# A change to a kernel

A Trainium2 kernel in raw Bass. Each change is traced through the code before it is run; then its result is given, and at the end why.

## The inputs

From the reference program:

~~~python
kernel_name = 'mk_audio_tower_d1_tok_audfeat256_r4_673788'
~~~

The reference program's inputs, by name, type and shape:

~~~text
x: float32 [64, 256, 64]
L0_tok_W_qry: float32 [64, 64]
L0_tok_W_key: float32 [64, 64]
L0_tok_v: float32 [64]
L0_tok_b: float32 [64]
L0_attn_WQ: float32 [64, 512]
L0_attn_WK: float32 [64, 512]
L0_attn_WV: float32 [64, 512]
L0_attn_Wout: float32 [512, 64]
L0_attn_bout: float32 [64]
L0_ffn_Wg: float32 [8, 64]
L0_ffn_bg: float32 [8]
L0_ffn_W1: float32 [8, 256, 64]
L0_ffn_b1: float32 [8, 256]
L0_ffn_W2: float32 [8, 64, 256]
L0_ffn_b2: float32 [8, 64]
~~~

## The kernel

This version passes the check below. Parts that the changes do not touch are left out, as marked.

~~~python
import concourse.bass as bass
import concourse.mybir as mybir
import numpy as np
from contextlib import ExitStack
F32 = mybir.dt.float32
BF16 = mybir.dt.bfloat16
I32 = mybir.dt.int32
ALU = mybir.AluOpType
ACT = mybir.ActivationFunctionType
AX = mybir.AxisListType
BATCH, LENGTH, C = 64, 256, 64
WIN = 9
TOKENS = LENGTH - WIN + 1
HALF = TOKENS // 2
PAIR = 2 * TOKENS
HEADS, HP = 8, 4
EXPERTS, HID = 8, 256
EP = EXPERTS // 2
PAIRS = BATCH // 2
QUARTER = 63
PADDED = 4 * QUARTER
EPS = 1e-5
ATTN_SCALE = float(np.float32(1.0) / np.sqrt(np.float32(8.0)).astype(np.float32))
RSQRT_GUESS = 0x5F3759DF
PE_STEPS = [
# ... lines 26 to 34 left out
LAG = {step: lag for step, lag, _, _ in PE_STEPS}
BANK = {step: bank for step, _, bank, _ in PE_STEPS}
PLACE = {step: n for n, (step, _, _, _) in enumerate(PE_STEPS)}
TURNS = PAIRS + 6
def bank_users():
    last, before = {}, {}
    for turn in range(TURNS):
        for step, lag, bank, banks in PE_STEPS:
            p = turn - lag
            if 0 <= p < PAIRS:
                before[step, p] = []
                for b in range(bank, bank + banks):
                    if b in last and last[b] not in before[step, p]:
                        before[step, p].append(last[b])
                    last[b] = (step, p)
    return before
def latest(*steps):
    return max(steps, key=lambda step: (LAG[step], PLACE[step]))
CONSTS = {}
# ... lines 54 to 59 left out
CONST_COLS = _at
CONST_KEPT = CONSTS["vplace"][0]
def hi_half(ap):
    return ap.bitcast(BF16).rearrange("p (n two) -> p n two", two=2)[:, :, 1]
def audio_tower(nc, io):
    ctx = ExitStack()
    with ctx:
        def sb(name, shape, dt=F32):
            return ctx.enter_context(nc.sbuf_tensor(name, shape, dt))
        def sem(name):
            return ctx.enter_context(nc.semaphore(name))
# ... lines 71 to 86 left out
        kq = sb("kq", [128, 2, 264])
        tanh = sb("tanh", [128, WIN, PADDED])
        sc = sb("sc", [128, 128])
        smax = sb("smax", [QUARTER, 8])
        sexp = sb("sexp", [QUARTER, 8, WIN])
        ssum = sb("ssum", [QUARTER, 8])
        srec = sb("srec", [QUARTER, 8])
        sn = sb("sn", [128, 4, 3, 32])
        wt = sb("wt", [128, PADDED])
        band = sb("band", [128, 2, 2, 128])
        ht = sb("ht", [128, 3, TOKENS])
# ... lines 98 to 125 left out
        psum = ctx.enter_context(nc.psum_tensor("psum", [128, 8, 512], F32))
        filled = {step: sem(f"filled_{step}") for step, _, _, _ in PE_STEPS}
        drained = {step: sem(f"drained_{step}") for step, _, _, _ in PE_STEPS}
        before = bank_users()
        seen = {}
        def hold(eng, signal, value):
            if value > seen.get((eng, signal.name), 0):
                eng.wait_ge(signal, value)
                seen[eng, signal.name] = value
        def until_filled(eng, step, p):
            hold(eng, filled[step], p + 1)
        def until_drained(eng, step, p):
            hold(eng, drained[step], p + 1)
        def bank_of(step):
            return psum[:, BANK[step], :]
        def banks_of(step):
            return psum[:, BANK[step]:BANK[step] + 2, :]
        def cst(name, rows=128):
            a, b = CONSTS[name]
            return const[0:rows, a:b]
        ident = cst("ident")
        wq_in = prob[0:64, 0, 0:512]
# ... lines 148 to 154 left out
        w1_in = hid[0:C, 0:3, :, :].rearrange("p a b n -> p (a b n)")[:, 0:EXPERTS * HID]
        zeroed = sem("zeroed")
        loaded = sem("loaded")
        late_loaded = sem("late_loaded")
        w_mapped_pe = sem("w_mapped_pe")
        w_mapped = sem("w_mapped")
        x_loaded = [sem("x_loaded0"), sem("x_loaded1")]
        xt_loaded = [sem("xt_loaded0"), sem("xt_loaded1")]
        t_summed = sem("t_summed")
        tanh_done = sem("tanh_done")
        s_exped = sem("s_exped")
        s_normed = sem("s_normed")
        n_ready = sem("n_ready")
        den_loaded = [sem("den_loaded0"), sem("den_loaded1")]
        den_inverted = sem("den_inverted")
        first_loaded = sem("first_loaded")
        m_stored = [sem("m_stored0"), sem("m_stored1")]
        n2_ready = sem("n2_ready")
        gate_shifted = sem("gate_shifted")
        gate_exped = sem("gate_exped")
        comb_ready = sem("comb_ready")
        y_summed = sem("y_summed")
        out_ready = sem("out_ready")
        out_stored = [sem("out_stored0"), sem("out_stored1")]
        dve_step = sem("dve_step")
        xt_v = io["xT"].rearrange("(j b) c l -> j (b c) l", b=2)
        x_v = io["x"].rearrange("(j b) (lt p) c -> j p (b lt) c", b=2, p=128)
        out_v = io["out"].rearrange("(j b) (half r) c -> j r (b half) c", b=2, r=HALF)
        block = ctx.enter_context(nc.Block())
        EARLY_LOADS, LATE_LOADS, FIRST_LOADS = 10, 8, 5
        spare = [b for b in range(8) if b not in (BANK["kq"], BANK["hn"])]
        def stage(turn, lag, step, *what):
            p = turn - lag
            if 0 <= p < PAIRS:
                step(p, *what)
        @block.sync
        def _(sp):
            sp.dma_start(const[:, :], io["const"][:, 0:CONST_KEPT]).then_inc(first_loaded, 16)
            sp.wait_ge(zeroed, 1)
            for w, name in ((key_w, "W_key"), (qry_w, "W_qry")):
                for b in range(2):
                    sp.dma_start(w[64 * b:64 * b + 64, 64 * b:64 * b + 64], io[name]).then_inc(first_loaded, 16)
            sp.wait_ge(zeroed, 2)
            def set_up():
                loads = [(wo_in, io["Wout"].rearrange("(h p) c -> p h c", p=128)),
                         (w1[C - 1:C, :, :], io["b1"][0:1]), (w1[2 * C - 1:2 * C, :, :], io["b1"][1:2]),
                         (o_bias[0:64, :], io["bout"]), (o_bias[64:128, :], io["bout"]),
                         (w2[:, :, :], io["W2T"]), (b2[:, :], io["b2T"]), (g_w[C - 1:C, :], io["bg"])]
                for to, of in loads:
                    sp.dma_start(to, of).then_inc(late_loaded, 16)
                assert len(loads) == LATE_LOADS
            def load_columns(p):
                until_filled(sp, "kq", p - 2)
                sp.dma_start(xt[:, p % 2, 0:LENGTH], xt_v[p]).then_inc(xt_loaded[p % 2], 16)
            def load_rows(p):
                until_filled(sp, "agg", p - 2)
                sp.dma_start(xin[:, p % 2, :, :, :].rearrange("p b lt c -> p (b lt) c"), x_v[p]
                             ).then_inc(x_loaded[p % 2], 16)
            def maxima(p):
                until_drained(sp, "mt", p)
                sp.dma_start(g[C - 1:128:C, p % 2, :, :], mneg[:, :]).then_inc(m_stored[p % 2], 16)
            def denominators(p):
                hold(sp, den_inverted, p)
                for i in range(4):
                    until_drained(sp, f"av{i}", p)
                sp.dma_start(den[:, :], ut[C - 1:128:C, p % 2, :, :, :]).then_inc(den_loaded[p % 2], 16)
            def store(p):
                sp.wait_ge(out_ready, 2 * (p + 1))
                sp.dma_start(out_v[p], res[:, p % 2, :, :, :].rearrange("r b half c -> r (b half) c")
                             ).then_inc(out_stored[p % 2], 16)
# ... lines 225 to 232 left out
            for n in range(2):
                sp.wait_ge(out_stored[n], 16 * (PAIRS // 2))
        @block.gpsimd
        def _(pool):
            steps = [0]
            def link(ins):
                steps[0] += 1
                ins.then_inc(y_summed, 1)
                pool.wait_ge(y_summed, steps[0])
            def expert_sum(p, half):
                hold(pool, out_stored[p % 2], 16 * (p // 2))
                until_drained(pool, f"yn{half}", p)
                q = yw[:, half]
                for width in (4, 2, 1):
                    link(nc.gpsimd.tensor_tensor(q[:, :, 0:width, :], q[:, :, 0:width, :],
                                                 q[:, :, width:2 * width, :], ALU.add))
                nc.gpsimd.tensor_tensor(res[:, p % 2, :, half, :], q[:, :, 0, :],
                                        h2[:, p % 3, 2 * half:2 * half + 2, :], ALU.add).then_inc(out_ready, 1)
            def query_plus_key(p):
                until_filled(pool, "sc", p - 1)
                until_drained(pool, "kq", p)
                rows = PADDED // WIN
                q = kq[:, 1, 0:PADDED].rearrange("p (a e) -> p a e", e=WIN)
                k = kq[:, 0, 0:PADDED + WIN].rearrange("p (a e) -> p a e", e=WIN)
                for r in range(WIN):
                    t = tanh[:, r, :].rearrange("p (a e) -> p a e", e=WIN)
                    last = nc.gpsimd.tensor_tensor(t[:, :, 0:r + 1], q[:, :, 0:r + 1],
                                                   k[:, 0:rows, r:r + 1].broadcast_to([128, rows, r + 1]),
                                                   ALU.add)
                    if r < WIN - 1:
                        nc.gpsimd.tensor_tensor(t[:, :, r + 1:WIN], q[:, :, r + 1:WIN],
                                                k[:, 1:rows + 1, r:r + 1].broadcast_to([128, rows, WIN - 1 - r]),
                                                ALU.add)
                last.then_inc(t_summed, 1)
            for turn in range(TURNS):
                stage(turn, 5, expert_sum, 1)
                stage(turn, 0, query_plus_key)
                stage(turn, 4, expert_sum, 0)
        @block.scalar
        def _(act):
            def relu(p, e):
                until_filled(act, f"l2_{(e // 2 + 2) % 4}", p if e >= 4 else p - 1)
                until_filled(act, f"l1_{e}", p)
                nc.scalar.activation(hid[:, e % 4, :, :], banks_of(f"l1_{e}")[:, :, 0:PAIR], ACT.Relu
                                     ).then_inc(drained[f"l1_{e}"], 1)
            def expert_out(p, ep):
                until_filled(act, latest("yn0", "yn1"), p - 1)
                until_filled(act, f"l2_{ep}", p)
                nc.scalar.activation(yt[:, ep, :], bank_of(f"l2_{ep}")[:, 0:PAIR], ACT.Identity,
                                     bias=b2[:, ep:ep + 1]).then_inc(drained[f"l2_{ep}"], 1)
            def scores_exp(p, i):
                until_filled(act, f"av{(i // 2 + 2) % 4}", p if i >= 4 else p - 1)
                until_filled(act, f"s{i}", p)
                nc.scalar.activation(prob[0:HALF, i % 4, :].rearrange("p (k n) -> p k n", k=2),
                                     banks_of(f"s{i}")[0:HALF, :, 0:PAIR], ACT.Exp).then_inc(drained[f"s{i}"], 1)
            def attn_sums(p, i):
                until_drained(act, f"rb{i // 2}", p - 2)
                until_filled(act, f"av{i}", p)
                nc.scalar.activation(ut[:, p % 2, i // 2, 2 * (i % 2):2 * (i % 2) + 2, :],
                                     bank_of(f"av{i}")[:, 0:PAIR].rearrange("p (k n) -> p k n", k=2), ACT.Copy
                                     ).then_inc(drained[f"av{i}"], 1)
            def window_exp(p):
                until_drained(act, "scn", p)
                nc.scalar.activation(sexp[:, :, :], sexp[:, :, :], ACT.Exp).then_inc(s_exped, 1)
            def h2_rows(p):
                hold(act, out_ready, 2 * (p - 2))
                until_filled(act, "h2n", p)
                nc.scalar.activation(h2[:, p % 3, :, :].rearrange("p q c -> p (q c)"),
                                     bank_of("h2n")[0:HALF, 0:4 * C], ACT.Copy).then_inc(drained["h2n"], 1)
            def norm1_cols(p):
                until_filled(act, latest("g0", "g1", *[f"s{i}" for i in range(8)], *[f"mx{i}" for i in range(8)]), p - 2)
                until_filled(act, "nst", p)
                nc.scalar.activation(nst[:, p % 2, :], bank_of("nst")[:, 0:PAIR], ACT.Copy
                                     ).then_inc(drained["nst"], 1)
            def norm2_cols(p):
                until_filled(act, latest("gate", *[f"l1_{e}" for e in range(EXPERTS)]), p - 2)
                until_filled(act, "n2st", p)
                nc.scalar.activation(n2st[:, p % 2, :], bank_of("n2st")[:, 0:PAIR], ACT.Copy
                                     ).then_inc(drained["n2st"], 1)
            def gate_exp(p):
                act.wait_ge(gate_shifted, p + 1)
                nc.scalar.activation(gexp[:, :, :], gexp[:, :, :], ACT.Exp).then_inc(gate_exped, 1)
            def gram_out(p, i):
                until_filled(act, latest(*[f"s{n}" for n in range(8) if n // 2 % 2 == i],
                                         *[f"mx{n}" for n in range(4 * i, 4 * i + 4)]), p - 2)
                until_filled(act, f"g{i}", p)
                nc.scalar.activation(g[:, p % 2, 2 * i:2 * i + 2, :], banks_of(f"g{i}")[:, :, 0:PAIR], ACT.Copy
                                     ).then_inc(drained[f"g{i}"], 1)
            def window_tanh(p):
                act.wait_ge(t_summed, p + 1)
                t = tanh[:, :, :].rearrange("p r w -> p (r w)")
                nc.scalar.activation(t, t, ACT.Tanh, bias=tok_b[:, :]).then_inc(tanh_done, 1)
            def maxima(p):
                hold(act, m_stored[(p + 1) % 2], 16 * ((p + 1) // 2))
                until_filled(act, "mt", p)
                nc.scalar.activation(mneg[:, :], bank_of("mt")[0:16, 0:TOKENS], ACT.Copy, scale=-1.0
                                     ).then_inc(drained["mt"], 1)
            def set_up_products():
                act.wait_ge(late_loaded, 16 * LATE_LOADS)
                act.wait_ge(w_mapped_pe, 2)
                for par in range(2):
                    nc.scalar.activation(a_w[:, :, par, :],
                                         psum[:, spare[par], 0:HP * C].rearrange("p (h c) -> p h c", h=HP),
                                         ACT.Copy, scale=ATTN_SCALE)
                for par in range(2):
                    last = nc.scalar.activation(o_w[64 * par:64 * par + 64, :, :].rearrange("p h c -> p (h c)"),
                                                psum[64 * par:64 * par + 64, spare[2 + par], 0:HP * C], ACT.Copy)
                last.then_inc(w_mapped, 1)
            loads = [(wq_in, io["WQ"]), (wk_in, io["WK"]), (wv_in, io["WV"]), (w1_in, io["W1T"]), (g_in, io["WgT"]),
                     (tok_b[0:64, :], io["b"]), (tok_b[64:128, :], io["b"]),
                     (tok_v[0:64, :], io["v"]), (tok_v[64:128, :], io["v"]),
                     (vplace[:, :, :], io["const"][:, CONST_KEPT:].rearrange("p (r m) -> p r m", m=32))]
            for to, of in loads:
                act.dma_start(to, of).then_inc(loaded, 16)
            assert len(loads) == EARLY_LOADS
            act.wait_ge(loaded, 16 * EARLY_LOADS)
            for turn in range(TURNS):
                stage(turn, 1, window_exp)
# ... lines 351 to 383 left out
                stage(turn, 3, relu, 1)
        @block.vector
        def _(dve):
            V = nc.vector
            steps, marks = [0], {}
            def mark(ins, *of):
                steps[0] += 1
                ins.then_inc(dve_step, 1)
                marks[of] = steps[0]
            def after(*of):
                hold(dve, dve_step, marks[of])
            def link(ins):
                mark(ins, "link")
                after("link")
            V.memset(key_w[:, :], 0.0)
            V.memset(qry_w[:, :], 0.0).then_inc(zeroed, 1)
            for t in (wt[:, :], rden[:, :], xt[:, :, LENGTH:264], kq[:, :, :], sc[:, :], sn[:, :, :, :]):
                V.memset(t, 0.0)
            for o in (1, 2):
                V.memset(n2[:, :, o * C - 1:o * C], 1.0)
                last = V.memset(nn[:, :, :, o * C - 1:o * C], 1.0)
            last.then_inc(zeroed, 1)
            dve.wait_ge(zeroed, 2)
            dve.wait_ge(first_loaded, 16 * FIRST_LOADS)
            def set_up():
                dve.wait_ge(loaded, 16 * EARLY_LOADS)
                of = cst("pick").rearrange("p (k par o) -> p k par o", par=2, o=1)
                V.tensor_copy(pick[:, :, :].rearrange("p k (par c) -> p k par c", par=2),
                              of.broadcast_to([128, 8, 2, C]))
                V.tensor_scalar(vplace[:, :, :], vplace[:, :, :], tok_v[:, 0:1], None,
                                ALU.mult).then_inc(w_mapped, 1)
                dve.wait_ge(w_mapped_pe, 1)
                V.tensor_copy(g_w[0:C - 1, :], psum[0:C - 1, spare[4], 0:EXPERTS])
                for c in range(2):
                    rows = slice(64 * c, 64 * c + C - 1)
                    for k in range(2):
                        V.tensor_copy(w1[rows, 4 * k:4 * k + 4, :].rearrange("p e n -> p (e n)"),
                                      psum[rows, spare[2 + k], :])
                V.tensor_copy(wq_map[:, :, :, :], psum[:, spare[0], 0:HP * C]
                              .rearrange("p (h o c) -> p h o c", h=HP, o=1).broadcast_to([128, HP, 2, C]))
                V.tensor_copy(wkv_map[:, :, :, :].rearrange("p k h c -> p (k h c)"), psum[:, spare[1], 0:2 * HP * C]
                              ).then_inc(w_mapped, 1)
            def centred(s, src, c):
                link(V.tensor_reduce(s[:, 0, :], src, AX.X, ALU.add))
                link(V.tensor_scalar(s[:, 1, :], s[:, 0, :], -1.0 / C, None, ALU.mult))
                return V.tensor_tensor(c, src, s[:, 1, :].rearrange("p (q o) -> p q o", o=1)
                                       .broadcast_to([HALF, 4, C]), ALU.add)
            def variance(s, c, q):
                link(V.tensor_tensor(q, c, c, ALU.mult))
                link(V.tensor_reduce(s[:, 2, :], q, AX.X, ALU.add))
                link(V.tensor_scalar(s[:, 2, :], s[:, 2, :], 1.0 / C, EPS, ALU.mult, ALU.add))
                v, y = s[:, 2, :], s[:, 3, :]
                link(V.tensor_single_scalar(y.bitcast(I32), v.bitcast(I32), 1, ALU.logical_shift_right))
                return V.tensor_scalar(y.bitcast(I32), y.bitcast(I32), -1.0, float(RSQRT_GUESS), ALU.mult, ALU.add)
            def normal_rows(s, c, to):
                v, y, t = s[:, 2, :], s[:, 3, :], s[:, 4, :]
                for _ in range(3):
                    link(V.scalar_tensor_tensor(t, y, -0.5, y, ALU.mult, ALU.mult))
                    link(V.tensor_tensor(t, t, v, ALU.mult))
                    link(V.scalar_tensor_tensor(y, t, 1.5, y, ALU.add, ALU.mult))
                twice = [HALF, 4, 2, C - 1]
                return V.tensor_tensor(to.rearrange("p q (o c) -> p q o c", o=2)[:, :, :, 0:C - 1],
                                       c[:, :, 0:C - 1].rearrange("p q (o c) -> p q o c", o=1).broadcast_to(twice),
                                       y.rearrange("p (q o z) -> p q o z", o=1, z=1).broadcast_to(twice), ALU.mult)
            def invert(p):
                until_filled(dve, latest("rb0", "rb1"), p - 1)
                dve.wait_ge(den_loaded[p % 2], 16 * (p // 2 + 1))
                link(V.reciprocal(rden[0:16, :], den[:, :]))
                for n in range(2):
                    whole = rden[32 * n:32 * n + 16, :]
                    ins = V.tensor_tensor(rden[32 * n + 32:32 * n + 48, :], whole, hi_half(whole), ALU.subtract)
                    if n == 0:
                        link(ins)
                ins.then_inc(den_inverted, 1)
            def normalise(p, b):
                until_filled(dve, "op", p - 1)
                until_filled(dve, f"rb{b}", p)
                V.tensor_tensor(utn[:, b, :, :].rearrange("p (k r) s -> p k (r s)", k=2),
                                banks_of(f"rb{b}")[:, :, 0:PAIR],
                                ut[:, p % 2, b, :, :].rearrange("p (k r) s -> p k (r s)", k=2), ALU.mult
                                ).then_inc(drained[f"rb{b}"], 1)
            def weigh(p, half):
                hold(dve, comb_ready, p + 1)
                hold(dve, out_ready, 2 * p)
                until_filled(dve, f"yn{half}", p)
                V.tensor_tensor(yw[:, half].rearrange("p q e c -> p (q e) c"),
                                banks_of(f"yn{half}")[0:HALF].rearrange("p k (e c) -> p (k e) c", c=C),
                                comb[:, p % 2, 2 * half:2 * half + 2, :].rearrange("p q (e o) -> p (q e) o", o=1)
                                .broadcast_to([HALF, 16, C]), ALU.mult).then_inc(drained[f"yn{half}"], 1)
            def row_max(p, i):
                four, b, st = i // 4, i // 2 % 2, i % 2
                until_filled(dve, "mt", p - 1)
                until_filled(dve, f"mx{i}", p)
                V.tensor_reduce(mx[:, st, :, 2 * four:2 * four + 2, b],
                                banks_of(f"mx{i}")[:, :, 0:PAIR].rearrange("p r (k s) -> p r k s", k=2),
                                AX.X, ALU.max).then_inc(drained[f"mx{i}"], 1)
            def score_rows(p):
                until_filled(dve, "scn", p - 1)
                until_filled(dve, "sc", p)
                V.tensor_copy(sc[:, 0:QUARTER], bank_of("sc")[:, 0:QUARTER]).then_inc(drained["sc"], 1)
            def softmax_shift(p):
                until_filled(dve, "scn", p)
                s = (bank_of("scn")[0:QUARTER, 0:128].rearrange("p (j m) -> p j m", m=32)[:, :, 0:2 * WIN]
                     .rearrange("p j (b r) -> p j b r", b=2))
                link(V.tensor_reduce(smax[:, :].rearrange("p (j b) -> p j b", b=2), s, AX.X, ALU.max))
                V.tensor_tensor(sexp[:, :, :].rearrange("p (j b) r -> p j b r", b=2), s,
                                smax[:, :].rearrange("p (j b o) -> p j b o", b=2, o=1)
                                .broadcast_to([QUARTER, 4, 2, WIN]), ALU.subtract).then_inc(drained["scn"], 1)
            def softmax_norm(p):
                dve.wait_ge(s_exped, p + 1)
                link(V.tensor_reduce(ssum[:, :], sexp[:, :, :], AX.X, ALU.add))
                link(V.reciprocal(srec[:, :], ssum[:, :]))
                until_filled(dve, "et", p - 1)
                link(V.tensor_tensor(sn[0:QUARTER, :, 0, 0:2 * WIN].rearrange("p j (b r) -> p j b r", b=2),
                                     sexp[:, :, :].rearrange("p (j b) r -> p j b r", b=2),
                                     srec[:, :].rearrange("p (j b o) -> p j b o", b=2, o=1)
                                     .broadcast_to([QUARTER, 4, 2, WIN]), ALU.mult))
                high = sn[0:QUARTER, :, :, :].bitcast(BF16).rearrange("p j n (m two) -> p j n m two", two=2)
                for n in range(2):
                    ins = V.tensor_tensor(sn[0:QUARTER, :, n + 1, 0:2 * WIN], sn[0:QUARTER, :, n, 0:2 * WIN],
                                          high[:, :, n, 0:2 * WIN, 1], ALU.subtract)
                    if n == 0:
                        link(ins)
                ins.then_inc(s_normed, 1)
            def window_weights(p):
                until_filled(dve, "rp", p - 1)
                until_filled(dve, "et", p)
                V.tensor_copy(wt[0:96, :], bank_of("et")[0:96, 0:PADDED]).then_inc(drained["et"], 1)
            def band_weights(p):
                until_filled(dve, "agg", p - 1)
                until_filled(dve, "rp", p)
                V.tensor_tensor(band[:, :, :, :].rearrange("p b t w -> p b (t w)"),
                                bank_of("rp").rearrange("p (b w) -> p b w", b=2),
                                cst("band").rearrange("p (o w) -> p o w", o=1).broadcast_to([128, 2, 256]),
                                ALU.mult).then_inc(drained["rp"], 1)
            def window_out(p):
                until_drained(dve, "op", p - 3)
                until_filled(dve, "agg", p)
                V.tensor_copy(ht[:, p % 3, :], bank_of("agg")[:, 0:TOKENS]).then_inc(drained["agg"], 1)
            def centre1(p):
                hold(dve, n_ready, p)
                until_filled(dve, "hn", p)
                centred(stat[:, 0], bank_of("hn")[0:HALF, 0:4 * C].rearrange("p (q c) -> p q c", c=C), cen[:, 0]
                        ).then_inc(drained["hn"], 1)
            def variance1(p):
                until_drained(dve, "hn", p)
                mark(variance(stat[:, 0], cen[:, 0], sqr[:, 0]), "variance1", p)
            def norm1(p):
                after("variance1", p)
                until_filled(dve, latest("nst", "av0", "av1", "av2", "av3"), p - 2)
                normal_rows(stat[:, 0], cen[:, 0], nn[:, p % 2]).then_inc(n_ready, 1)
            def residual(p):
                until_filled(dve, "h2n", p - 1)
                until_filled(dve, "op", p)
                V.scalar_tensor_tensor(h2t[:, :], bank_of("op")[:, 0:TOKENS], o_bias[:, 0:1], ht[:, p % 3, :],
                                       ALU.add, ALU.add).then_inc(drained["op"], 1)
            def centre2(p):
                hold(dve, n2_ready, p)
                until_drained(dve, "h2n", p)
                mark(centred(stat[:, 1], h2[:, p % 3], cen[:, 1]), "centre2", p)
            def variance2(p):
                after("centre2", p)
                mark(variance(stat[:, 1], cen[:, 1], sqr[:, 1]), "variance2", p)
            def norm2(p):
                after("variance2", p)
                until_filled(dve, "n2st", p - 1)
                normal_rows(stat[:, 1], cen[:, 1], n2[:, :, :]).then_inc(n2_ready, 1)
            def gate_scores(p):
                hold(dve, comb_ready, p)
                until_filled(dve, "gate", p)
                V.tensor_copy(lg[:, :, :].rearrange("p q e -> p (q e)"), bank_of("gate")[0:HALF, 0:4 * EXPERTS]
                              ).then_inc(drained["gate"], 1)
                until_drained(dve, "gate", p)
                link(V.tensor_reduce(gmax[:, :], lg[:, :, :], AX.X, ALU.max))
                V.tensor_tensor(gexp[:, :, :], lg[:, :, :], gmax[:, :].rearrange("p (q o) -> p q o", o=1)
                                .broadcast_to([HALF, 4, EXPERTS]), ALU.subtract).then_inc(gate_shifted, 1)
            def gate_ranks(p):
                every = [HALF, 4, EXPERTS, EXPERTS]
                link(V.tensor_tensor(beats[:, :, :, :],
                                     lg[:, :, :].rearrange("p q (o e) -> p q o e", o=1).broadcast_to(every),
                                     lg[:, :, :].rearrange("p q (e o) -> p q e o", o=1).broadcast_to(every),
                                     ALU.is_ge))
                link(V.tensor_tensor(duel[:, :, :, :].rearrange("p q e f -> p q (e f)"),
                                     beats[:, :, :, :].rearrange("p q e f -> p q (e f)"),
                                     cst("lower", HALF).rearrange("p (o e) -> p o e", o=1)
                                     .broadcast_to([HALF, 4, EXPERTS * EXPERTS]), ALU.mult))
                link(V.tensor_tensor(beats[:, :, :, :], duel[:, :, :, :],
                                     duel[:, :, :, :].rearrange("p q e f -> p q f e"), ALU.subtract))
                link(V.tensor_reduce(rank[:, :, :], beats[:, :, :, :], AX.X, ALU.add))
                mark(V.tensor_tensor(rank[:, :, :], rank[:, :, :],
                                     cst("rankmax", HALF).rearrange("p (o e) -> p o e", o=1)
                                     .broadcast_to([HALF, 4, EXPERTS]), ALU.is_lt), "ranks", p)
            def gate_weights(p):
                after("ranks", p)
                dve.wait_ge(gate_exped, p + 1)
                link(V.tensor_tensor(rank[:, :, :], rank[:, :, :], gexp[:, :, :], ALU.mult))
                link(V.tensor_reduce(gmax[:, :], rank[:, :, :], AX.X, ALU.add))
                link(V.reciprocal(gmax[:, :], gmax[:, :]))
                V.tensor_tensor(comb[:, p % 2], rank[:, :, :], gmax[:, :].rearrange("p (q o) -> p q o", o=1)
                                .broadcast_to([HALF, 4, EXPERTS]), ALU.mult).then_inc(comb_ready, 1)
            def keys_queries(p):
                hold(dve, t_summed, p)
                until_filled(dve, "kq", p)
                V.tensor_copy(kq[:, :, 0:LENGTH], bank_of("kq").rearrange("p (k n) -> p k n", k=2)
                              ).then_inc(drained["kq"], 1)
            for turn in range(TURNS):
                stage(turn, 2, centre1)
# ... lines 591 to 617 left out
                stage(turn, 3, invert)
                stage(turn, 1, window_out)
                stage(turn, 3, normalise, 0)
                stage(turn, 3, normalise, 1)
        @block.tensor
        def _(pe):
            mm = nc.tensor.matmul
            pe.wait_ge(zeroed, 2)
            pe.wait_ge(first_loaded, 16 * FIRST_LOADS)
            def set_up():
                pe.wait_ge(loaded, 16 * EARLY_LOADS)
                tmap = cst("tmap", 64)
                mm(psum[0:64, spare[4], 0:EXPERTS], tmap, g_in, start=True, stop=True)
                of = w1_in.rearrange("p (e c n) -> p e c n", e=EXPERTS, c=2)
                for c in range(2):
                    for k in range(4):
                        mm(psum[64 * c:64 * c + 64, spare[2 + k // 2], k % 2 * 256:k % 2 * 256 + 256], tmap,
                           of[:, 2 * k:2 * k + 2, c, :], start=True, stop=True)
                for k, w in enumerate((wq_in, wk_in, wv_in)):
                    for hp in range(HP):
                        at = hp * C if k == 0 else ((k - 1) * HP + hp) * C
                        last = mm(psum[:, spare[min(k, 1)], at:at + C], w[:, 128 * hp:128 * hp + 128], tmap,
                                  start=True, stop=True)
                last.then_inc(w_mapped_pe, 1)
                pe.wait_ge(w_mapped, 2)
            def set_up_products():
                pe.wait_ge(late_loaded, 16 * LATE_LOADS)
                for par in range(2):
                    r = slice(64 * par, 64 * par + 64)
                    for hp in range(HP):
                        at = slice(hp * C, hp * C + C)
                        mm(psum[:, spare[par], at], wq_map[r, hp].rearrange("p o c -> p (o c)"), wkv_map[r, 0, hp],
                           start=True, stop=True)
                        last = mm(psum[r, spare[2 + par], at], wkv_map[r, 1, hp], wo_in[r, hp, :],
                                  start=True, stop=True)
                last.then_inc(w_mapped_pe, 1)
                pe.wait_ge(w_mapped, 3)
            def flip(out, of):
                rows = of.shape[0]
                return nc.tensor.transpose(out, of, ident[0:rows, 0:rows])
            def free(step, p):
                for other, q in before[step, p]:
                    until_drained(pe, other, q)
            def ln_cols(q):
                at = (q % 2) * TOKENS + (q // 2) * HALF
                return slice(at, at + HALF)
            def layer1(p, e):
                free(f"l1_{e}", p)
                until_drained(pe, "n2st", p)
                for c in range(2):
                    at = slice(64 * c, 64 * c + 64)
                    last = mm(banks_of(f"l1_{e}")[:, c, 0:PAIR], w1[at, e, :], n2st[at, p % 2, :],
                              start=True, stop=True)
                last.then_inc(filled[f"l1_{e}"], 1)
            def score(p, i):
                b, four, tt = i // 4, i // 2 % 2, i % 2
                keys = slice(b * TOKENS + tt * HALF, b * TOKENS + (tt + 1) * HALF)
                free(f"s{i}", p)
                hold(pe, m_stored[p % 2], 16 * (p // 2 + 1))
                for par in range(2):
                    rows = slice(64 * par, 64 * par + 64)
                    last = mm(banks_of(f"s{i}")[0:HALF, par, 0:PAIR], nst[rows, p % 2, keys],
                              g[rows, p % 2, 2 * four:2 * four + 2, b * TOKENS:(b + 1) * TOKENS],
                              start=True, stop=True)
                last.then_inc(filled[f"s{i}"], 1)
            def gram(p, i):
                free(f"g{i}", p)
                until_drained(pe, "nst", p)
                for k in range(2):
                    rows = slice(64 * k, 64 * k + 64)
                    last = mm(banks_of(f"g{i}")[:, k, 0:PAIR], a_w[rows, 2 * i + k, :, :].rearrange("p r c -> p (r c)"),
                              nst[rows, p % 2, :], start=True, stop=True)
                last.then_inc(filled[f"g{i}"], 1)
            def row_max(p, i):
                four, b, st = i // 4, i // 2 % 2, i % 2
                free(f"mx{i}", p)
                until_drained(pe, f"g{four}", p)
                at = b * TOKENS + st * (TOKENS - 128)
                for k in range(2):
                    for par in range(2):
                        rows = slice(64 * par, 64 * par + 64)
                        last = mm(banks_of(f"mx{i}")[:, par, TOKENS * k:TOKENS * k + TOKENS],
                                  hi_half(g[rows, p % 2, 2 * four + k, at:at + 128]),
                                  hi_half(nst[rows, p % 2, b * TOKENS:(b + 1) * TOKENS]), start=True, stop=True)
                last.then_inc(filled[f"mx{i}"], 1)
            def gate(p):
                free("gate", p)
                until_drained(pe, "n2st", p)
                for q in range(4):
                    last = mm(bank_of("gate")[0:HALF, EXPERTS * q:EXPERTS * q + EXPERTS], n2st[0:C, p % 2, ln_cols(q)],
                              g_w[:, :], start=True, stop=True)
                last.then_inc(filled["gate"], 1)
            def layer2(p, ep):
                free(f"l2_{ep}", p)
                for e in (2 * ep, 2 * ep + 1):
                    until_drained(pe, f"l1_{e}", p)
                for c in range(2):
                    for par in range(2):
                        e = 2 * ep + par
                        last = mm(bank_of(f"l2_{ep}")[64 * par:64 * par + 64, 0:PAIR], w2[:, 2 * e + c, :],
                                  hid[:, e % 4, c, :], start=(c == 0), stop=(c == 1))
                last.then_inc(filled[f"l2_{ep}"], 1)
            def attend_sum(p, i):
                b = i // 2
                free(f"av{i}", p)
                for tt in range(2):
                    until_drained(pe, f"s{2 * i + tt}", p)
                for tt in range(2):
                    for par in range(2):
                        last = mm(bank_of(f"av{i}")[64 * par:64 * par + 64, 0:PAIR], nn[:, p % 2, 2 * tt + b, 0:C],
                                  prob[0:HALF, (2 * i + tt) % 4, par * PAIR:(par + 1) * PAIR],
                                  start=(tt == 0), stop=(tt == 1))
                last.then_inc(filled[f"av{i}"], 1)
            def window_sum(p):
                free("agg", p)
                pe.wait_ge(x_loaded[p % 2], 16 * (p // 2 + 1))
                until_drained(pe, "rp", p)
                for lt in range(2):
                    w0 = lt * (TOKENS - 128)
                    for b in range(2):
                        last = mm(bank_of("agg")[64 * b:64 * b + 64, w0:w0 + 128], xin[:, p % 2, b, lt, :],
                                  band[:, b, lt, :], start=(lt == 0), stop=(lt == 1), skip_group_check=True)
                last.then_inc(filled["agg"], 1)
            def project(p):
                free("op", p)
                for b in range(2):
                    until_drained(pe, f"rb{b}", p)
                for hp in range(HP):
                    for b in range(2):
                        last = mm(bank_of("op")[64 * b:64 * b + 64, 0:TOKENS], o_w[:, hp, :],
                                  utn[:, b, hp, :], start=(hp == 0), stop=(hp == HP - 1))
                last.then_inc(filled["op"], 1)
            def window_scores(p):
                free("sc", p)
                pe.wait_ge(tanh_done, p + 1)
                for r in range(WIN):
                    for qt in range(4):
                        last = mm(bank_of("sc")[32 * qt:32 * qt + 32, 0:QUARTER], vplace[:, r, :],
                                  tanh[:, r, QUARTER * qt:QUARTER * (qt + 1)], start=(r == 0), stop=(r == WIN - 1))
                last.then_inc(filled["sc"], 1)
            def window_rows(p):
                free("scn", p)
                until_drained(pe, "sc", p)
                flip(bank_of("scn")[:, 0:128], sc[:, :]).then_inc(filled["scn"], 1)
            def window_weights(p):
                free("et", p)
                pe.wait_ge(s_normed, p + 1)
                for qt in range(4):
                    last = flip(bank_of("et")[0:96, QUARTER * qt:QUARTER * qt + 128],
                                sn[:, qt, :, :].rearrange("p n m -> p (n m)"))
                last.then_inc(filled["et"], 1)
            def window_spread(p):
                free("rp", p)
                until_drained(pe, "et", p)
                spread = hi_half(cst("spread")).rearrange("p (b t l) -> p b t l", b=2, t=2)
                for b in range(2):
                    for lt in range(2):
                        w0 = lt * (TOKENS - 128)
                        last = mm(bank_of("rp")[:, (2 * b + lt) * 128:(2 * b + lt + 1) * 128], spread[:, b, lt, :],
                                  hi_half(wt[:, w0:w0 + 128]), start=True, stop=True)
                last.then_inc(filled["rp"], 1)
            def h_rows(p):
                free("hn", p)
                until_drained(pe, "agg", p)
                for half in range(2):
                    last = flip(bank_of("hn")[0:HALF, 128 * half:128 * half + 128],
                                ht[:, p % 3, half * HALF:(half + 1) * HALF])
                last.then_inc(filled["hn"], 1)
            def norm1_cols(p):
                free("nst", p)
                pe.wait_ge(n_ready, p + 1)
                for q in range(4):
                    last = flip(bank_of("nst")[:, ln_cols(q)], nn[:, p % 2, q, :])
                last.then_inc(filled["nst"], 1)
            def keys_queries(p):
                free("kq", p)
                pe.wait_ge(xt_loaded[p % 2], 16 * (p // 2 + 1))
                mm(bank_of("kq")[:, 0:LENGTH], key_w[:, :], xt[:, p % 2, 0:LENGTH], start=True, stop=True)
                mm(bank_of("kq")[:, LENGTH:2 * LENGTH], qry_w[:, :], xt[:, p % 2, WIN // 2:WIN // 2 + LENGTH],
                   start=True, stop=True).then_inc(filled["kq"], 1)
            def maxima(p):
                free("mt", p)
                for i in range(8):
                    until_drained(pe, f"mx{i}", p)
                for st in range(2):
                    at = st * (TOKENS - 128)
                    last = flip(bank_of("mt")[0:16, at:at + 128], mx[:, st].rearrange("p r h b -> p (r h b)"))
                last.then_inc(filled["mt"], 1)
            def inverses(p, b):
                free(f"rb{b}", p)
                hold(pe, den_inverted, p + 1)
                for hp in range(HP):
                    last = mm(banks_of(f"rb{b}")[:, hp // 2, TOKENS * (hp % 2):TOKENS * (hp % 2) + TOKENS],
                              pick[:, HP * b + hp, :], hi_half(rden[:, :]), start=True, stop=True)
                last.then_inc(filled[f"rb{b}"], 1)
            def h2_rows(p):
                free("h2n", p)
                until_drained(pe, "op", p)
                for half in range(2):
                    last = flip(bank_of("h2n")[0:HALF, 128 * half:128 * half + 128],
                                h2t[:, half * HALF:(half + 1) * HALF])
                last.then_inc(filled["h2n"], 1)
            def norm2_cols(p):
                free("n2st", p)
                pe.wait_ge(n2_ready, p + 1)
                for q in range(4):
                    last = flip(bank_of("n2st")[:, ln_cols(q)], n2[:, q, :])
                last.then_inc(filled["n2st"], 1)
            def expert_rows(p, half):
                free(f"yn{half}", p)
                for ep in range(EP):
                    until_drained(pe, f"l2_{ep}", p)
                for b in range(2):
                    for ep in range(EP):
                        last = flip(banks_of(f"yn{half}")[0:HALF, b, 128 * ep:128 * ep + 128],
                                    yt[:, ep, ln_cols(2 * half + b)])
                last.then_inc(filled[f"yn{half}"], 1)
# ... lines 835 to 892 left out
    def put(name, a):
        lo, hi = CONSTS[name]
        out[:a.shape[0], lo:hi] = a.reshape(a.shape[0], -1)
# ... lines 896 to 913 left out
def kernel(x, L0_tok_W_qry, L0_tok_W_key, L0_tok_v, L0_tok_b, L0_attn_WQ, L0_attn_WK, L0_attn_WV, L0_attn_Wout,
# ... lines 915 to 917 left out
    def lay(a, axes=None, shape=None):
        a = np.asarray(a)
        a = a if axes is None else a.transpose(axes)
        return np.ascontiguousarray(a if shape is None else a.reshape(shape))
# ... lines 922 to 934 left out
    io = {name: nc.dram_tensor(f"in_{name}", a.shape, F32, kind="ExternalInput").ap() for name, a in arrays.items()}
    io["out"] = nc.dram_tensor("out", (BATCH, TOKENS, C), F32, kind="ExternalOutput").ap()
# ... lines 937 to 940 left out
~~~

## The check

Each version is built for the chip and then run in the instruction-level simulator with its race detector on. The run must end, and the outputs must be finite and agree with the reference within bounds. A version can fail by a data race, a semaphore race, a deadlock, NaN or inf, wrong values, a read of memory that it has not written, or a refusal by the build. The simulator fills memory that was never written with NaN and refuses most reads of bytes that still belong to an earlier tile.

## Change 1, to the kernel above

~~~diff
--- before.py
+++ after.py
@@ -177,10 +177,13 @@
         out_ready = sem("out_ready")
         out_stored = [sem("out_stored0"), sem("out_stored1")]
         dve_step = sem("dve_step")
+        v_placed = sem("v_placed")
+        first_summed = sem("first_summed")
         xt_v = io["xT"].rearrange("(j b) c l -> j (b c) l", b=2)
         x_v = io["x"].rearrange("(j b) (lt p) c -> j p (b lt) c", b=2, p=128)
         out_v = io["out"].rearrange("(j b) (half r) c -> j r (b half) c", b=2, r=HALF)
         block = ctx.enter_context(nc.Block())
+        FIRST_SUMS = 4
         EARLY_LOADS, LATE_LOADS, FIRST_LOADS = 10, 8, 5
         spare = [b for b in range(8) if b not in (BANK["kq"], BANK["hn"])]
         def stage(turn, lag, step, *what):
@@ -254,15 +257,15 @@
                 rows = PADDED // WIN
                 q = kq[:, 1, 0:PADDED].rearrange("p (a e) -> p a e", e=WIN)
                 k = kq[:, 0, 0:PADDED + WIN].rearrange("p (a e) -> p a e", e=WIN)
-                for r in range(WIN):
+                for r in range(WIN if p else FIRST_SUMS):
                     t = tanh[:, r, :].rearrange("p (a e) -> p a e", e=WIN)
                     last = nc.gpsimd.tensor_tensor(t[:, :, 0:r + 1], q[:, :, 0:r + 1],
                                                    k[:, 0:rows, r:r + 1].broadcast_to([128, rows, r + 1]),
                                                    ALU.add)
                     if r < WIN - 1:
-                        nc.gpsimd.tensor_tensor(t[:, :, r + 1:WIN], q[:, :, r + 1:WIN],
-                                                k[:, 1:rows + 1, r:r + 1].broadcast_to([128, rows, WIN - 1 - r]),
-                                                ALU.add)
+                        last = nc.gpsimd.tensor_tensor(t[:, :, r + 1:WIN], q[:, :, r + 1:WIN],
+                                                       k[:, 1:rows + 1, r:r + 1].broadcast_to([128, rows, WIN - 1 - r]),
+                                                       ALU.add)
                 last.then_inc(t_summed, 1)
             for turn in range(TURNS):
                 stage(turn, 5, expert_sum, 1)
@@ -320,6 +323,8 @@
                                      ).then_inc(drained[f"g{i}"], 1)
             def window_tanh(p):
                 act.wait_ge(t_summed, p + 1)
+                if p == 0:
+                    act.wait_ge(first_summed, 1)
                 t = tanh[:, :, :].rearrange("p r w -> p (r w)")
                 nc.scalar.activation(t, t, ACT.Tanh, bias=tok_b[:, :]).then_inc(tanh_done, 1)
             def maxima(p):
@@ -405,13 +410,27 @@
             last.then_inc(zeroed, 1)
             dve.wait_ge(zeroed, 2)
             dve.wait_ge(first_loaded, 16 * FIRST_LOADS)
+            def first_sums():
+                until_drained(dve, "kq", 0)
+                rows = PADDED // WIN
+                q = kq[:, 1, 0:PADDED].rearrange("p (a e) -> p a e", e=WIN)
+                k = kq[:, 0, 0:PADDED + WIN].rearrange("p (a e) -> p a e", e=WIN)
+                for r in range(FIRST_SUMS, WIN):
+                    t = tanh[:, r, :].rearrange("p (a e) -> p a e", e=WIN)
+                    last = V.tensor_tensor(t[:, :, 0:r + 1], q[:, :, 0:r + 1],
+                                           k[:, 0:rows, r:r + 1].broadcast_to([128, rows, r + 1]), ALU.add)
+                    if r < WIN - 1:
+                        last = V.tensor_tensor(t[:, :, r + 1:WIN], q[:, :, r + 1:WIN],
+                                               k[:, 1:rows + 1, r:r + 1].broadcast_to([128, rows, WIN - 1 - r]), ALU.add)
+                last.then_inc(first_summed, 1)
             def set_up():
                 dve.wait_ge(loaded, 16 * EARLY_LOADS)
                 of = cst("pick").rearrange("p (k par o) -> p k par o", par=2, o=1)
                 V.tensor_copy(pick[:, :, :].rearrange("p k (par c) -> p k par c", par=2),
                               of.broadcast_to([128, 8, 2, C]))
                 V.tensor_scalar(vplace[:, :, :], vplace[:, :, :], tok_v[:, 0:1], None,
-                                ALU.mult).then_inc(w_mapped, 1)
+                                ALU.mult).then_inc(v_placed, 1)
+                first_sums()
                 dve.wait_ge(w_mapped_pe, 1)
                 V.tensor_copy(g_w[0:C - 1, :], psum[0:C - 1, spare[4], 0:EXPERTS])
                 for c in range(2):
@@ -639,7 +658,7 @@
                         last = mm(psum[:, spare[min(k, 1)], at:at + C], w[:, 128 * hp:128 * hp + 128], tmap,
                                   start=True, stop=True)
                 last.then_inc(w_mapped_pe, 1)
-                pe.wait_ge(w_mapped, 2)
+                pe.wait_ge(w_mapped, 1)
             def set_up_products():
                 pe.wait_ge(late_loaded, 16 * LATE_LOADS)
                 for par in range(2):
@@ -651,7 +670,7 @@
                         last = mm(psum[r, spare[2 + par], at], wkv_map[r, 1, hp], wo_in[r, hp, :],
                                   start=True, stop=True)
                 last.then_inc(w_mapped_pe, 1)
-                pe.wait_ge(w_mapped, 3)
+                pe.wait_ge(w_mapped, 2)
             def flip(out, of):
                 rows = of.shape[0]
                 return nc.tensor.transpose(out, of, ident[0:rows, 0:rows])
@@ -749,6 +768,7 @@
                 last.then_inc(filled["op"], 1)
             def window_scores(p):
                 free("sc", p)
+                hold(pe, v_placed, 1)
                 pe.wait_ge(tanh_done, p + 1)
                 for r in range(WIN):
                     for qt in range(4):
~~~

### Trace

1. The diff, in order.
 - Declarations: new semaphores `v_placed` and `first_summed`; constant `FIRST_SUMS = 4`.
 - Pool `query_plus_key`: pair 0 runs r = 0..3 only, later pairs r = 0..8; `last` now also takes the second add of a row. Touches `tanh`, `kq`, `t_summed`.
 - ACT `window_tanh`: pair 0 also waits `first_summed` >= 1.
 - DVE: new `first_sums()` writes `tanh[:, 4..8, :]` from `kq`. `set_up` calls it after the `vplace` scaling, whose increment moves from `w_mapped` to `v_placed`.
 - PE: the two `w_mapped` waits drop from 2 and 3 to 1 and 2; `window_scores` holds on `v_placed` >= 1.

2. Coverage of `tanh` for pair 0. Pool: r = 0 writes e 0:1 and 1:9, up to r = 3, which writes 0:4 and 4:9. DVE: r = 4 writes 0:5 and 5:9; r = 7 writes 0:8 and 8:9; r = 8 writes 0:9 alone. All nine rows are filled, and the two engines' rows are disjoint. For p >= 1 `WIN if p else FIRST_SUMS` gives 9, so Pool does all of them.

3. Which Pool instruction signals? For p = 0 the final trip is r = 3, where `r < WIN - 1` holds. With the old code `last` would have been the first add of row 3, leaving the second uncovered. The new `last = nc.gpsimd.tensor_tensor(t[:, :, r + 1:WIN]...` moves the increment to the second add. Does its completion cover the earlier adds? The Trainium skill's GPSIMD page says each core starts the next instruction after its own share of the one before, and completion needs all eight cores' writes drained. So it does. For p = 1 and p = 31, r = 8 has no second add, and `last` is its first add, as before.

4. Operands of the DVE adds. `rows` = 252 // 9 = 28. `q` is [128, 28, 9]. `k` covers 261 columns, [128, 29, 9]; `k[:, 1:rows + 1, ...]` ends at 29. Columns 256..260 of `kq` come from `V.memset` over `kq[:, :, :]`, ordered by `dve.wait_ge(zeroed, 2)`. Both inputs are SBUF fp32 starting at partition 0, so they share a quadrant; the hang on mixed quadrants does not arise. The shared port with Pool costs time only.

5. Read of `kq` on DVE after its own copy. DVE program order alone does not make a read-after-write safe. `until_drained(dve, "kq", 0)` waits `drained["kq"]` >= 1, which is the increment on the `keys_queries(0)` copy. That closes the visibility question.

6. Can that wait block for ever? It requires `keys_queries(0)` to be issued on DVE before `set_up`. The order of those calls is in a left-out part. The printed lines are consistent with it: `spare` excludes `BANK["kq"]`, which keeps that bank free of set-up products, and PE and DVE wait only `zeroed` and `first_loaded` before their loops, while `set_up` waits `loaded`. Were the call order the reverse, DVE would stall on its own future increment. Nothing printed shows that.

7. Rest of the start-up chain. PE `set_up` waits `loaded`, issues its products and increments `w_mapped_pe` to 1, needing nothing from `first_sums`. DVE finishes the sums, waits `w_mapped_pe` >= 1, copies, and raises `w_mapped` to 1. PE passes 1. `set_up_products` raises `w_mapped_pe` to 2; ACT passes `act.wait_ge(w_mapped_pe, 2)` and raises `w_mapped` to 2; PE passes 2. DVE needs no ACT result in that stretch, so no printed cycle appears.

8. Do the renumbered waits admit a wrong increment? The `w_mapped` increments left in print are DVE's last copy and ACT's `last`. ACT's needs PE past the first wait, so value 1 can only be DVE's. The old pair of DVE increments is split, and no printed waiter keeps the old numbers. A waiter in a left-out part cannot be seen.

9. `vplace`. Its reader `window_scores` now has `hold(pe, v_placed, 1)`, which names the writer's own increment. The load precedes the scaling through `loaded` >= 160. `w_mapped` >= 1 comes from a later DVE instruction as well.

10. `tanh` between engines. ACT reads all rows after `t_summed` >= 1 and `first_summed` >= 1. The DVE increment sits on the r = 8 add, and the skill describes the VectorE queue as strict FIFO; earlier adds precede it on the same pipeline, as with the passing `last.then_inc(zeroed, 1)`, though that likeness alone is not proof. The skill adds that a held or following DVE instruction starts after the previous pipeline drains, so rows 4..7 have landed before. Pool's rewrite for pair 1 waits `until_filled(pool, "sc", 0)`, which follows `tanh_done`, which follows both sums.

11. `kq` overwritten for pair 1. `hold(dve, t_summed, 1)` used to cover every reader; it now covers Pool's four rows only. Is DVE's own read ordered before DVE's write? The kernel guards some such same-engine pairs explicitly, for instance `until_drained(dve, "op", p - 3)` over `ht`, so the question matters. `keys_queries(1)` also waits `until_filled(dve, "kq", 1)`. That increment is from PE, and PE `set_up` ends on `pe.wait_ge(w_mapped, 1)`, raised by a DVE instruction issued after `first_sums`. If PE `set_up` precedes its `keys_queries(1)`, the chain is complete; the exact call is left out, but the pair-0 window scores need the set-up's early `vplace` scaling in the old code, placing it early.

12. Other first uses: `first_summed` and `v_placed` each get one increment. `first_sums` is defined before `set_up`. Two more semaphores are a small growth. Values are the same fp32 adds.

13. Weighing: the riskiest new accesses are DVE's reads of `kq`, closed at the front by `until_drained(dve, "kq", 0)` and at the back by the `w_mapped` to `filled["kq"]` chain. The residual risk is the hidden call order. The forecast is that the version passes.

Verdict before the run: it passes the check (chance of passing: 84 in 100).

### Result

The version passed the check. It also gave the right result on a Trainium2 chip.

## Why change 1 passed

A near version failed with a data race:

~~~text
RaceCondition: Single-core race (core 0)
READ(tanh) without proper synchronization with prior op WRITE(tanh) which is Pool instruction #13, but this READ is only synchronized with Pool instructions through #12.
Prior Instruction I-522 :  PL TensorTensor out=[dt.float32@tanh_set+760:[[2268, 128], [9, 28], [1, 5]]] in=[dt.float32@kq_set+268:[[528, 128], [9, 28], [1, 5]], dt.float32@kq_set+12:[[528, 128], [9, 28], [0, 5]]] op=AluOpType.add 
[cut]
~~~

From that version to this one:

~~~diff
--- before.py
+++ after.py
@@ -264,7 +264,7 @@
                                                    ALU.add)
                     if r < WIN - 1:
-                        nc.gpsimd.tensor_tensor(t[:, :, r + 1:WIN], q[:, :, r + 1:WIN],
-                                                k[:, 1:rows + 1, r:r + 1].broadcast_to([128, rows, WIN - 1 - r]),
-                                                ALU.add)
+                        last = nc.gpsimd.tensor_tensor(t[:, :, r + 1:WIN], q[:, :, r + 1:WIN],
+                                                       k[:, 1:rows + 1, r:r + 1].broadcast_to([128, rows, WIN - 1 - r]),
+                                                       ALU.add)
                 last.then_inc(t_summed, 1)
             for turn in range(TURNS):
~~~

The place most easily broken is the end of Pool's share of `tanh` for pair 0. In the earlier kernel the loop ended at r = 8, where `if r < WIN - 1` is false, so `last` was the first and only add of that row. With `range(WIN if p else FIRST_SUMS)` pair 0 ends at r = 3, which has two adds. `last = nc.gpsimd.tensor_tensor(t[:, :, r + 1:WIN], ...` lets `last.then_inc(t_summed, 1)` sit on the second one.

The near version lacked that assignment, so its increment sat on the first add. Its message names the second: the output offset 760 is 252 * 3 + 4, with 5 elements, so row 3 columns 4:9, and the input offset 12 is 9 + 3. The read was synchronized only through Pool #12, while this write is #13. The reader is cut off; it is likely the `window_tanh` activation, which waits `t_summed`.

The rule comes from the message and the code: a wait covers the compute instruction that carries the increment and the compute instructions before it on that engine, not one issued after. The other five rows reach ACT through `first_summed`, on DVE's last add. DVE's reads of `kq` follow `until_drained(dve, "kq", 0)`. The near version was not run on a chip as far as printed.

The trace in hindsight. Step 3 decided it, naming the same second add of row 3.

Step 10 is false where it says a "following DVE instruction starts after the previous pipeline drains, so rows 4..7 have landed before". The Trainium skill calls that drain a start-to-start gap and not a data-visibility fence, and only a held instruction waits for all earlier ones to finish. What covers rows 4..7 is the increment on the last of DVE's nine adds, an order the simulator accepted.

Steps 6 and 11 rested partly on left-out call order, and step 8 on no unseen waiter. The pass settles that no deadlock or detected race arises there in the simulator. The chip run gave the right result.

To carry over. When a change shortens a loop whose last trip was special, check that the increment after it still sits on the final instruction of the new last trip.
